# A change to a kernel

A Trainium2 kernel in raw Bass. Each change is traced through the code before it is run; then its result is given, and at the end why.

## The inputs

From the reference program:

~~~python
kernel_name = 'mk_flamingo_gated_d2_seqx_r8_7ef913'
~~~

The reference program's inputs, by name, type and shape:

~~~text
x: float32 [8, 256, 128]
ctx_768: float32 [8, 512, 96]
g_xattn: float32 [2]
g_ffn: float32 [2]
L0_xattn_Wq: float32 [128, 512]
L0_xattn_Wk: float32 [96, 512]
L0_xattn_Wv: float32 [96, 512]
L0_xattn_Wo: float32 [512, 128]
L0_xattn_bo: float32 [128]
L0_ffn_W_qkv: float32 [128, 384]
L0_ffn_b_qkv: float32 [384]
L0_ffn_W_gate: float32 [128, 8]
L0_ffn_b_gate: float32 [8]
L0_ffn_W_experts: float32 [8, 128, 128]
L0_ffn_b_experts: float32 [8, 128]
L1_xattn_Wq: float32 [128, 128]
L1_xattn_bq: float32 [128]
L1_xattn_Wkv: float32 [96, 256]
L1_xattn_bkv: float32 [256]
L1_xattn_Wo: float32 [128, 128]
L1_xattn_bo: float32 [128]
L1_ffn_router_w: float32 [8, 128]
L1_ffn_expert_weights: float32 [8, 128, 128]
~~~

## The kernel

This version passes the check below. Parts that the changes do not touch are left out, as marked.

~~~python
from contextlib import ExitStack
import numpy as np
import concourse.bass as bass
from concourse import mybir
ALU = mybir.AluOpType
ACT = mybir.ActivationFunctionType
AX = mybir.AxisListType
F32 = mybir.dt.float32
BF16 = mybir.dt.bfloat16
U32 = mybir.dt.uint32
P = 128
BATCH, SEQ, KV, CD = 8, 256, 512, 96
QT = SEQ // P
XH, XD = 8, 64
H8, D8 = 16, 8
NPAIR = H8 // 2
NE = 8
KROWS = 6 * D8
MROWS = KROWS + 2
EPS = 1e-5
KEYS = {"F": SEQ, "B": KV}
SLOTS = {"X": 4, "F": 4, "B": 7}
BANKS = 8
HOP, OUT, LAND = .07, .18, 2.0
class Plan:
    def __init__(self):
        self.jobs, self.line, self.wide, self.drain = {}, {}, {}, {}
    def job(self, engine, s, name, b, k, busy, *after):
        key = engine, s, name, b, k
        before = self.line.get((engine, s, name))
        self.jobs[key] = busy, after + ((before,) if before else ())
        self.line[engine, s, name] = key
    def fill(self, engine, wide, s, name, b, k, busy, drain, pe=(), own=()):
        self.wide[s, name, b, k] = wide
        self.drain[s, name, b, k] = engine
        self.job("PE", s, name, b, k, busy, *pe)
        self.job(engine, s, name, b, k, drain, ("PE", s, name, b, k), *own)
def plan_norm(p, s, b, source, last_use):
    p.job("DVE", s, "ls", b, 0, 1.1, source, ("DVE", s, "xh", b - 1, 0))
    p.job("POOL", s, "rs", b, 0, 1.0, ("DVE", s, "ls", b, 0))
    p.job("DVE", s, "xh", b, 0, .85, ("POOL", s, "rs", b, 0), ("PE", s, "ln", b - 1, 0))
    p.fill("DVE", 0, s, "ln", b, 0, .25, .43, [("DVE", s, "xh", b, 0)], last_use)
# ... lines 43 to 70 left out
def plan_gate(p, s, b, busy):
    p.fill("DVE", 0, s, "gate", b, 0, .25, .85, [("DVE", s, "ln", b, 0)], [("DVE", s, "gx", b - 1, len(busy) - 1)])
    p.job("ACT", s, "gx", b, 0, .25, ("DVE", s, "gate", b, 0))
    for k, us in enumerate(busy):
        p.job("DVE", s, "gx", b, k, us, ("ACT", s, "gx", b, 0), ("DVE", s, "moe", b - 1, 3), ("POOL", s, "fin", b - 1, 0))
def plan_moe(p, s, b, last, old):
    for k in range(4):
        freed = "POOL", s, "moe", b - (k < 2), (k - 2) % 4
        p.fill("DVE", 0, s, "moe", b, k, .9, .69, [("DVE", s, "ln", b, 0)], [("DVE", s, "gx", b, last), freed])
        p.job("POOL", s, "moe", b, k, 1.65 if k % 2 else 1.2, ("DVE", s, "moe", b, k))
    p.job("POOL", s, "fin", b, 0, 1.7, ("POOL", s, "moe", b, 3), old)
def plan_stack(p, s, b, busy, writes, source, old):
    p.job("DVE", s, "sp", b, 0, busy, source)
    p.job("SP", s, "sw", b, 0, .4 * writes, ("DVE", s, "sp", b, 0), ("SP", s, "sr", b - 1, 0))
    p.job("SP", s, "sr", b, 0, 2.8 if s == "F" else 1.4, ("SP", s, "sw", b, 0), old)
def plan_attend(p, s, b, stacked, v, units, old):
    n = KEYS[s] // P
    maxima = H8 * n // 4
    for k in range(maxima):
        p.fill("DVE", 1, s, "mx8", b, k, .35, 1.25, stacked, [("DVE", s, "mT8", b - 1, 0)])
    p.fill("DVE", 0, s, "mT8", b, 0, .25, .85, [("DVE", s, "mx8", b, maxima - 1)], [("SP", s, "mw", b - 1, 0)])
    p.job("SP", s, "mw", b, 0, .35, ("DVE", s, "mT8", b, 0), ("SP", s, "mr", b - 1, 0))
    p.job("SP", s, "mr", b, 0, 1.25, ("SP", s, "mw", b, 0), ("PE", s, "e8", b - 1, units - 1))
    for k in range(units):
        g = units * b + k - SLOTS[s]
        p.fill("ACT", 1, s, "e8", b, k, .4, 1.03, [("SP", s, "mr", b, 0)], [("PE", s, "pv8", g // units, g % units // n)])
    for k in range(4):
        p.fill("ACT", 0, s, "pv8", b, k, .6 * n, .39, [("ACT", s, "e8", b, n * (k + 1) - 1), v], [("PE", s, "oT", b - 1, 1)])
    for k in range(QT):
        p.fill("DVE", 0, s, "oT", b, k, .5, .95 if s == "F" else .58, [("ACT", s, "pv8", b, 3)], old)
def plan_f(p, b):
    plan_norm(p, "F", b, ("DVE", "X", "out", b, 0), [("PE", "F", "moe", b - 1, 3)])
    p.fill("ACT", 0, "F", "qk", b, 0, 1.0, 1.95, [("DVE", "F", "ln", b, 0)], [("SP", "F", "sw", b - 1, 0)])
    plan_gate(p, "F", b, (1.2, .9, 1.1))
    plan_stack(p, "F", b, 1.85, 6, ("ACT", "F", "qk", b, 0), ("PE", "F", "e8", b - 1, NPAIR - 1))
    p.fill("DVE", 0, "F", "v8", b, 0, .5, .43, [("DVE", "F", "ln", b, 0)], [("PE", "F", "pv8", b - 1, 3)])
    plan_moe(p, "F", b, 2, ("DVE", "F", "oT", b - 1, 1))
    p.fill("DVE", 0, "F", "wT", b, 0, .25, .4, [("DVE", "F", "gx", b, 2)])
    p.fill("DVE", 0, "F", "wb", b, 0, .45, .49, [("DVE", "F", "wT", b, 0)], [("POOL", "F", "fin", b, 0)])
    plan_attend(p, "F", b, [("SP", "F", "sr", b, 0)], ("DVE", "F", "v8", b, 0), NPAIR,
                [("DVE", "F", "wb", b, 0), ("POOL", "B", "xb", b - 1, 0), ("DVE", "B", "xh", b - 1, 0)])
def plan_k(p, b):
    p.job("SP", "K", "ctx", b, 0, .4, ("PE", "K", "kk", b - 1, 0), ("PE", "K", "vv", b - 1, 1))
    p.fill("ACT", 0, "K", "kk", b, 0, 1.0, 1.4, [("SP", "K", "ctx", b, 0)], [("SP", "K", "sw", b - 1, 0)])
    plan_stack(p, "K", b, 1.85, 3, ("ACT", "K", "kk", b, 0), ("PE", "B", "e8", b - 1, 2 * NPAIR - 1))
    for k in range(2):
        p.fill("DVE", 0, "K", "vv", b, k, .5, .43, [("SP", "K", "ctx", b, 0)], [("PE", "B", "pv8", b - 1, 3)])
def plan_b(p, b):
    plan_norm(p, "B", b, ("DVE", "F", "oT", b, 1), [("PE", "B", "qk", b - 1, 0)])
    p.job("POOL", "B", "xb", b, 0, .75, ("DVE", "F", "oT", b, 1), ("DVE", "B", "out8", b - 1, 0))
    p.fill("DVE", 0, "B", "qk", b, 0, .5, 1.0, [("DVE", "B", "ln", b, 0)], [("SP", "B", "sw", b - 1, 0)])
    plan_stack(p, "B", b, 1.35, 3, ("DVE", "B", "qk", b, 0), ("PE", "B", "e8", b - 1, 2 * NPAIR - 1))
    plan_attend(p, "B", b, [("SP", "K", "sr", b, 0), ("SP", "B", "sr", b, 0)], ("DVE", "K", "vv", b, 1), 2 * NPAIR,
                [("DVE", "B", "aT", b - 1, 0)])
    p.fill("DVE", 0, "B", "aT", b, 0, .25, .43, [("DVE", "B", "oT", b, 1)], [("DVE", "B", "out8", b - 1, 0)])
    p.fill("DVE", 0, "B", "out8", b, 0, .5, .49, [("DVE", "B", "aT", b, 0)], [("POOL", "B", "xb", b, 0), ("POOL", "C", "fin", b - 1, 0)])
def plan_c(p, b):
    plan_norm(p, "C", b, ("DVE", "B", "out8", b, 0), [("PE", "C", "moe", b - 1, 3)])
    plan_gate(p, "C", b, (1.2, .9, .9, 1.6))
    plan_moe(p, "C", b, 3, ("SP", "C", "out", b - 1, 0))
    p.job("SP", "C", "out", b, 0, .43, ("POOL", "C", "fin", b, 0))
def longest_ways(jobs):
    later = {key: [] for key in jobs}
    for key, (_, after) in jobs.items():
        for a in after:
# ... lines 136 to 147 left out
def slack(key):
    return OUT if key[0] == "PE" else LAND if key[0] == "SP" else 0.
def free_banks(wide, bank_free, now):
    if wide:
        i = min(range(0, BANKS, 2), key=lambda i: (max(now, bank_free[i], bank_free[i + 1]), -bank_free[i] - bank_free[i + 1]))
        return max(bank_free[i], bank_free[i + 1]), (i, i + 1)
    i = min(range(BANKS), key=lambda i: (max(now, bank_free[i]), -bank_free[i ^ 1], i))
    return bank_free[i], (i,)
def schedule():
# ... lines 157 to 168 left out
    over, before, order = {}, {}, {e: [] for e in free}
    for _ in range(len(jobs)):
# ... lines 171 to 187 left out
        e, fill = key[0], key[1:]
# ... lines 189 to 201 left out
        for a in later[key]:
            left[a] -= 1
            at[a] = max(at[a], over[key] + HOP * (a[0] != e))
            if left[a] == 0:
                could[a[0]].append(a)
    return order, bank_of, before, p.drain, over
ORDER, BANK, FORMER, DRAIN, OVER = schedule()
FULL_AT, DONE_AT = {}, {}
for n, fill in enumerate(ORDER["PE"]):
    FULL_AT[fill] = n + 1
for e in ("ACT", "DVE"):
    for fill in ORDER[e]:
        if DRAIN.get(fill) == e:
            DONE_AT[fill] = 1 + sum(DRAIN[other] == e for other in DONE_AT)
COUNTS = {
    "X": dict(xin=16, ctx=16, mv=1, rstd=1, xh=1, xb=1, ctb=1, mw=16, mr=16, psum=XH, pch=XH, vch=XH // 2 + 1),
    "F": dict(mv=1, rstd=1, xh=1, split=1, sw=6 * 16, sr=4 * 16, lg=1, eg=1, w=1, used=4, fin=1, mw=16, mr=32,
              xm=2, pch=8, vch=14),
    "K": dict(ctx=16, split=1, sw=3 * 16, sr=2 * 16, vch=2),
    "B": dict(mv=1, rstd=1, xh=1, xb=1, split=1, sw=3 * 16, sr=2 * 16, mw=16, mr=32, pch=1, vch=6),
    "C": dict(mv=1, rstd=1, xh=1, lg=1, eg=1, w=1, used=4, fin=1, out=16, pch=8, vch=15),
}
class Waiter:
    def __init__(self, engine):
        self.engine, self.passed = engine, {}
    def wait_ge(self, sem, value):
        if value > self.passed.get(sem.name, 0):
            self.passed[sem.name] = value
            self.engine.wait_ge(sem, value)
def build(nc, a, out):
    ctx = ExitStack()
    with ctx:
        def sb(name, shape, dt=F32):
            return ctx.enter_context(nc.sbuf_tensor(name, shape, dt))
        def dram(name, shape, dt):
            return nc.dram_tensor(name, shape, dt, kind="Internal").ap()
        def sem(name):
            return ctx.enter_context(nc.semaphore(name))
# ... lines 240 to 249 left out
        wk8 = {"F": sb("wk8F", [P, P]), "B": sb("wk8B", [CD, P])}
        wv8 = {"F": sb("wv8F", [P, P]), "B": sb("wv8B", [CD, P])}
# ... lines 252 to 257 left out
        be = sb("be", [NE, P])
        nhalf = sb("nhalf", [P, QT])
        wg["C"], we["C"] = wg["B"], we["B"]
        def per(streams, name, shape, dt=F32):
            return {s: sb(name + s, shape, dt) for s in streams}
        xin = sb("xin", [P, QT, P])
        x1 = {"F": sb("x1", [P, QT, P]), "C": sb("x3", [P, QT, P])}
# ... lines 265 to 267 left out
        xb = per("XB", "xb", [P, QT, P])
        st6 = per("XFBC", "st6", [P, QT, 6])
        mv = per("XFBC", "mv", [P, QT, 2])
        ve = per("XFBC", "ve", [P, QT])
        rstd = per("XFBC", "rstd", [P, QT])
        xh = per("XFBC", "xh", [P, QT, P])
# ... lines 274 to 288 left out
        qk = {s: sb("qk" + s, [P, width[s]]) for s in "FKB"}
        parts = {s: sb("parts" + s, [P, 3, width[s]], BF16) for s in "FKB"}
        q8 = {s: sb("q8" + s, [P, NPAIR, SEQ], BF16) for s in "FB"}
        k8 = {s: sb("k8" + s, [P, NPAIR, KEYS[s]], BF16) for s in "FB"}
        v8 = {s: sb("v8" + s, [P, KEYS[s] // P, H8, 32]) for s in "FB"}
        mx8 = per("FB", "mx8", [P, QT, H8])
# ... lines 295 to 299 left out
        lg = per("FC", "lg", [P, QT, NE])
        nm = per("FC", "nm", [P, QT])
        eg = per("FC", "eg", [P, QT, NE])
# ... lines 303 to 316 left out
        fin = per("FC", "fin", [P, QT, P])
        mrow_d = dram("mrow_d", [XH, SEQ], F32)
        q_d = {s: dram("q_d" + s, [6, P, SEQ], BF16) for s in "FB"}
        k_d = {"F": dram("k_dF", [6, P, SEQ], BF16), "K": dram("k_dK", [6, P, KV], BF16)}
        m2_d = {s: dram("m2_d" + s, [2, H8, SEQ], BF16) for s in "FB"}
        psum = ctx.enter_context(nc.psum_tensor("psum", [P, BANKS, 512], F32))
        full = sem("full")
        done = {"ACT": sem("act_done"), "DVE": sem("dve_done")}
        S = {s: {n: sem(n + s) for n in COUNTS[s]} for s in COUNTS}
        w_first, w_loaded, c_set, tanh_done, bias_done = sem("w_first"), sem("w_loaded"), sem("c_set"), sem("tanh_done"), sem("bias_done")
        fold_ps, fold_ev = sem("fold_ps"), sem("fold_ev")
        def bank(s, name, b, k):
            i = BANK[s, name, b, k]
            wide = name in ("qp", "vp", "e", "e8", "mx", "mx8")
            return psum[:, i:i + 1 + wide, :].rearrange("p o n -> p (o n)")
        def is_full(s, name, b, k=0):
            return full, FULL_AT.get((s, name, b, k), 0)
        def is_done(s, name, b, k=0):
            fill = s, name, b, k
            return done[DRAIN[fill]] if fill in DRAIN else full, DONE_AT.get(fill, 0)
        def up_to(s, n, b, k):
            return S[s][n], b * COUNTS[s][n] + k
        def after(s, n, b):
            return S[s][n], (b + 1) * COUNTS[s][n]
# ... lines 341 to 354 left out
        W_FIRST, W_LOADS = 16 * len(first), 16 * len(loads)
        MEMSETS = 7
        FIRST_STAGES = "X"
        @block.sync
        def _(engine):
            sp = Waiter(engine)
            def load_x(b):
                sp.wait_ge(*after("X", "xh", b - 1))
                sp.wait_ge(*after("X", "xb", b - 1))
                engine.dma_start(xin[:], a["x"][b:b + 1].rearrange("o (t p) n -> p (o t) n", p=P)).then_inc(S["X"]["xin"], 16)
            def load_ctx(s, b):
                if s == "X":
                    sp.wait_ge(*after("X", "ctb", b - 1))
                    sp.wait_ge(*is_full("X", "vp", b - 1, 1))
                    sp.wait_ge(*is_full("X", "e", b - 1, XH - 1))
                else:
                    sp.wait_ge(*is_full("K", "kk", b - 1))
                    sp.wait_ge(*is_full("K", "vv", b - 1, 1))
                engine.dma_start(cT[s][0:CD], a["ctxT"][b:b + 1].rearrange("o c t -> (o c) t")).then_inc(S[s]["ctx"], 16)
            def store_parts(s, b):
                sp.wait_ge(*after(s, "split", b))
                sp.wait_ge(*after(s, "sr", b - 1))
                if s != "K":
                    for j, n in ((0, 3), (3, 2), (5, 1)):
                        engine.dma_start(q_d[s][j:j + n].rearrange("t p n -> p t n"), parts[s][:, 0:n, 0:SEQ]).then_inc(S[s]["sw"], 16)
                if s != "B":
                    k0, keys = (SEQ, SEQ) if s == "F" else (0, KV)
                    for t, (j, n) in enumerate(((0, 3), (3, 2), (5, 1))):
                        engine.dma_start(k_d[s][j:j + n].rearrange("t p n -> p t n"),
                                         parts[s][:, t:t + 1, k0:k0 + keys].broadcast_to([P, n, keys])).then_inc(S[s]["sw"], 16)
            def load_parts(s, b):
                sp.wait_ge(*after(s, "sw", b))
                to = "F" if s == "F" else "B"
                sp.wait_ge(*is_full(to, "e8", b - 1, NPAIR * KEYS[to] // SEQ - 1))
                for i in range(2):
                    r = 64 * i
                    if s != "K":
                        engine.dma_start(q8[s][r:r + KROWS], q_d[s].rearrange("j (d p i) n -> i (j d) p n", i=2, p=NPAIR)[i])\
                            .then_inc(S[s]["sr"], 16)
                    if s != "B":
                        engine.dma_start(k8[to][r:r + KROWS], k_d[s].rearrange("j (d p i) n -> i (j d) p n", i=2, p=NPAIR)[i])\
                            .then_inc(S[s]["sr"], 16)
            load_x(0)
            for dst, src in first:
                engine.dma_start(dst, src).then_inc(w_first, 16)
            sp.wait_ge(c_set, 1)
            load_ctx("X", 0)
            for dst, src in loads:
                engine.dma_start(dst, src).then_inc(w_loaded, 16)
            sp.wait_ge(c_set, MEMSETS)
            for s, name, b, k in ORDER["SP"]:
                if name == "xin" and b > 0:
                    load_x(b)
                elif name == "ctx" and (s, b) != ("X", 0):
                    load_ctx(s, b)
                elif name == "sw":
                    store_parts(s, b)
                elif name == "sr":
                    load_parts(s, b)
                elif (s, name) == ("X", "mw"):
                    sp.wait_ge(*is_done("X", "mT", b))
                    sp.wait_ge(*after("X", "mr", b - 1))
                    engine.dma_start(mrow_d, mrow[:]).then_inc(S["X"]["mw"], 16)
                elif (s, name) == ("X", "mr"):
                    sp.wait_ge(*after("X", "mw", b))
                    sp.wait_ge(*is_full("X", "e", b - 1, XH - 1))
                    engine.dma_start(qA[CD:CD + 1], mrow_d.rearrange("(o h) n -> o h n", o=1)).then_inc(S["X"]["mr"], 16)
                elif name == "mw":
                    sp.wait_ge(*is_done(s, "mT8", b))
                    sp.wait_ge(*after(s, "mr", b - 1))
                    engine.dma_start(m2_d[s].rearrange("t h n -> h t n"), m2[s][:]).then_inc(S[s]["mw"], 16)
                elif name == "mr":
                    sp.wait_ge(*after(s, "mw", b))
                    sp.wait_ge(*is_full(s, "e8", b - 1, NPAIR * KEYS[s] // SEQ - 1))
                    for i in range(2):
                        engine.dma_start(q8[s][64 * i + KROWS:64 * i + MROWS],
                                         m2_d[s].rearrange("t (p i) n -> i t p n", i=2)[i]).then_inc(S[s]["mr"], 16)
                elif name == "out":
                    sp.wait_ge(*after("C", "fin", b))
                    engine.dma_start(out[b:b + 1].rearrange("o (t p) n -> p (o t) n", p=P), fin["C"][:]).then_inc(S["C"]["out"], 16)
            sp.wait_ge(*after("C", "out", BATCH - 1))
        @block.tensor
        def _(engine):
            pe, mm, transpose = Waiter(engine), nc.tensor.matmul, nc.tensor.transpose
            pe.wait_ge(w_first, W_FIRST)
            for h in range(XH):
                fold = mm(psum[:, h // 4, (h % 4) * P:(h % 4) * P + CD], wqT[:, h, :], wkT[:, h, :], start=True, stop=True)
            fold.then_inc(fold_ps, 1)
            pe.wait_ge(fold_ev, 2)
            for s, name, b, k in ORDER["PE"]:
# ... lines 445 to 451 left out
                if name == "ln":
                    pe.wait_ge(*after(s, "xh", b))
                    for t in range(QT):
                        last = transpose(ps[:, t * P:(t + 1) * P], xh[s][:, t, :], ident[:])
# ... lines 456 to 459 left out
                elif name == "vp":
                    pe.wait_ge(*after("X", "ctx", b))
                    for j in range(2):
                        c = 2 * k + j
# ... lines 464 to 473 left out
                elif name == "e":
                    pe.wait_ge(*after("X", "mr", b))
                    pe.wait_ge(*is_done("X", "qp", b, k // 4))
                    for c in range(KV // P):
                        last = mm(ps[:, c * SEQ:(c + 1) * SEQ], cT["X"][:, c * P:(c + 1) * P], qA[:, k, :], start=True, stop=True)
                elif name == "pv":
                    pe.wait_ge(*is_done("X", "e", b, 2 * k + 1))
                    pe.wait_ge(*is_done("X", "vp", b, 1))
                    for c in range(KV // P):
                        for i in range(2):
                            h = 2 * k + i
                            mm(ps[64 * i:64 * i + 64, 0:SEQ], vX[:, c, h * XD:(h + 1) * XD],
                               prob[s][h % SLOTS[s]][:, c * SEQ:(c + 1) * SEQ], start=(c == 0), stop=(c == KV // P - 1))
                    pe.wait_ge(*up_to("X", "psum", b, 2 * k + 2))
                    for i in range(2):
                        last = mm(ps[64 * i:64 * i + 64, SEQ:2 * SEQ], ones[:], psum_k[(2 * k + i) % 4][:], start=True, stop=True)
# ... lines 490 to 501 left out
                elif name == "kk":
                    pe.wait_ge(*after("K", "ctx", b))
                    last = mm(ps[:, 0:KV], wk8["B"][:], cT["K"][0:CD, :], start=True, stop=True)
                elif name in ("v8", "vv"):
                    if s == "F":
                        pe.wait_ge(*is_done("F", "ln", b))
                    else:
                        pe.wait_ge(*after("K", "ctx", b))
                    for j in range(2):
                        c = 2 * k + j
                        tok = xT["F"][:, c * P:(c + 1) * P] if s == "F" else cT["K"][0:CD, c * P:(c + 1) * P]
                        last = mm(ps[:, j * P:(j + 1) * P], tok, wv8["F" if s == "F" else "B"][:], start=True, stop=True)
                elif name == "gate":
                    pe.wait_ge(*is_done(s, "ln", b))
                    for t in range(QT):
                        last = mm(ps[:, t * NE:(t + 1) * NE], xT[s][:, t * P:(t + 1) * P], wg[s][:], start=True, stop=True)
                elif name == "moe":
                    t, f = divmod(k, 2)
                    pe.wait_ge(*is_done(s, "ln", b))
                    last = mm(ps, xT[s][:, t * P:(t + 1) * P], we[s][:, f * 512:(f + 1) * 512], start=True, stop=True)
                elif name == "mx8":
                    pe.wait_ge(*after(s, "sr", b))
                    if s == "F":
                        for t in range(QT):
                            for i in range(2):
                                o = 2 * SEQ * i + SEQ * t
                                last = mm(ps[:, o:o + SEQ], q8[s][64 * i:64 * i + KROWS, k, t * P:(t + 1) * P],
                                          k8[s][64 * i:64 * i + KROWS, k, :], start=True, stop=True)
                    else:
                        pe.wait_ge(*after("K", "sr", b))
                        p, t = divmod(k, QT)
                        for i in range(2):
                            last = mm(ps[:, KV * i:KV * (i + 1)], q8[s][64 * i:64 * i + KROWS, p, t * P:(t + 1) * P],
                                      k8[s][64 * i:64 * i + KROWS, p, :], start=True, stop=True)
                elif name == "mT8":
                    pe.wait_ge(*is_done(s, "mx8", b, NPAIR * KEYS[s] // SEQ - 1))
                    for t in range(QT):
                        last = transpose(ps[0:H8, t * P:(t + 1) * P], mx8[s][:, t, :], ident[:])
                elif name == "wT":
                    pe.wait_ge(*after(s, "w", b))
                    for t in range(QT):
                        last = transpose(ps[0:NE, t * P:(t + 1) * P], w[s][:, t, :], ident[:])
                elif name == "wb":
                    pe.wait_ge(*is_done("F", "wT", b))
                    for t in range(QT):
                        last = mm(ps[:, t * P:(t + 1) * P], wT[:, t * P:(t + 1) * P], be[:], start=True, stop=True)
                elif name == "e8":
                    pe.wait_ge(*after(s, "mr", b))
                    p, c0 = (k, 0) if s == "F" else (k // 2, 2 * (k % 2))
                    for c in range(2):
# ... lines 552 to 555 left out
                elif name == "pv8":
                    n = KEYS[s] // P
                    pe.wait_ge(*is_done(s, "e8", b, n * (k + 1) - 1))
                    pe.wait_ge(*(is_done("F", "v8", b) if s == "F" else is_done("K", "vv", b, 1)))
                    for c in range(n):
                        for i in range(4):
# ... lines 562 to 580 left out
        def _(engine):
# ... lines 582 to 588 left out
            for s, name, b, k in ORDER["ACT"]:
                if s not in FIRST_STAGES:
                    act.wait_ge(w_loaded, W_LOADS)
                if name == "gx":
                    act.wait_ge(*after(s, "lg", b))
                    nc.scalar.activation(eg[s][:], lg[s][:], ACT.Exp).then_inc(S[s]["eg"], 1)
                    continue
                if name == "cb":
                    act.wait_ge(*after("X", "ctx", b))
                    act.wait_ge(*is_full("X", "mx", b - 1, XH - 1))
                    nc.scalar.activation(cTb[:], cT["X"][0:CD, :], ACT.Copy).then_inc(S["X"]["ctb"], 1)
# ... lines 600 to 616 left out
                elif name in ("qk", "kk"):
                    act.wait_ge(*after(s, "sw", b - 1))
                    for n, j in ((SEQ, 0), (SEQ, 1)) if s == "F" else ((KV, 1),):
                        at = slice(j * SEQ, j * SEQ + n) if s == "F" else slice(0, n)
# ... lines 621 to 624 left out
                elif name == "e8":
                    units = NPAIR * KEYS[s] // SEQ
                    g = units * b + k - SLOTS[s]
                    act.wait_ge(*is_full(s, "pv8", g // units, g % units // (KEYS[s] // P)))
                    nc.scalar.activation(prob[s][(units * b + k) % SLOTS[s]][:], ps, ACT.Exp, scale=float(D8) ** -0.5).then_inc(done["ACT"], 1)
                elif name == "pv8":
                    act.wait_ge(*is_full(s, "oT", b - 1, 1))
                    nc.scalar.activation(oU[s][:, k, :], ps[:, 0:SEQ], ACT.Copy).then_inc(done["ACT"], 1)
        @block.vector
        def _(engine):
            dve = Waiter(engine)
            links = {s: 0 for s in COUNTS}
            def link(s, ins):
                links[s] += 1
                ins.then_inc(S[s]["vch"], 1)
                dve.wait_ge(S[s]["vch"], links[s])
            def row(t):
                return t.rearrange("p (t o) -> p t o", o=1).broadcast_to([P, QT, NE])
            def gate_weights(s, b, k):
                if k == 0:
                    dve.wait_ge(*after(s, "eg", b))
                    link(s, nc.vector.tensor_reduce(sg[s][:], eg[s][:], AX.X, ALU.add))
                    link(s, nc.vector.reciprocal(sg[s][:], sg[s][:]))
# ... lines 648 to 665 left out
                else:
                    dve.wait_ge(*after("C", "fin", b - 1))
                    link(s, nc.vector.tensor_tensor(w[s][:], w0[s][:], w1[s][:], ALU.add))
                    link(s, nc.vector.tensor_reduce(ts[:], w[s][:], AX.X, ALU.add))
# ... lines 670 to 672 left out
                    link(s, nc.vector.tensor_tensor(wp[:], w[s][:], pr[s][:], ALU.mult))
                    nc.vector.tensor_reduce(cb[:], wp[:], AX.X, ALU.add).then_inc(S[s]["w"], 1)
            for s, name, b, k in ORDER["DVE"]:
                if s not in FIRST_STAGES:
                    dve.wait_ge(w_loaded, W_LOADS)
                    dve.wait_ge(c_set, MEMSETS)
                if name == "ls":
# ... lines 680 to 691 left out
                    for t in range(QT):
                        last = nc.vector.bn_aggr(mv[s][:, t, :], st6[s][:, t, :])
                    last.then_inc(S[s]["mv"], 1)
                    continue
                if name == "xh":
                    dve.wait_ge(*after(s, "rstd", b))
                    dve.wait_ge(*is_full(s, "ln", b - 1))
                    for t in range(QT):
                        last = nc.vector.tensor_scalar(xh[s][:, t, :], source[s][:, t, :], mv[s][:, t, 0:1], rstd[s][:, t:t + 1],
                                                       ALU.subtract, ALU.mult)
                    last.then_inc(S[s]["xh"], 1)
                    continue
                if name == "sp":
                    dve.wait_ge(*is_done(s, "kk" if s == "K" else "qk", b))
                    link(s, nc.vector.tensor_tensor(qk[s][:], qk[s][:], parts[s][:, 0, :], ALU.subtract))
                    link(s, nc.vector.tensor_copy(parts[s][:, 1, :], qk[s][:]))
                    nc.vector.tensor_tensor(parts[s][:, 2, :], qk[s][:], parts[s][:, 1, :], ALU.subtract).then_inc(S[s]["split"], 1)
                    continue
                if name == "gx":
# ... lines 711 to 716 left out
                if name == "ln":
                    if s == "X":
                        dve.wait_ge(*is_full("X", "qp", b - 1, 1))
                    else:
                        dve.wait_ge(*is_full(s, "qk" if s == "B" else "moe", b - 1, 0 if s == "B" else 3))
                        if s == "F":
                            dve.wait_ge(*is_full("F", "qk", b - 1))
                            dve.wait_ge(*is_full("F", "v8", b - 1))
                    nc.vector.tensor_copy(xT[s][:], ps[:, 0:SEQ]).then_inc(drained, 1)
                elif name == "qk":
                    dve.wait_ge(*after("B", "sw", b - 1))
                    nc.vector.tensor_scalar(parts[s][:, 0, :], ps[:, 0:SEQ], bq8[s][:, 0:1], None, ALU.add)
                    nc.vector.tensor_scalar(qk[s][:], ps[:, 0:SEQ], bq8[s][:, 0:1], None, ALU.add).then_inc(drained, 1)
                elif name == "mx":
                    dve.wait_ge(*is_full("X", "mT", b - 1))
                    nc.vector.tensor_reduce(mxA[:, :, k], ps.rearrange("p (t n) -> p t n", t=QT), AX.X, ALU.max,
                                            negate=True).then_inc(drained, 1)
                elif name == "mT":
                    dve.wait_ge(*after("X", "mw", b - 1))
                    nc.vector.tensor_copy(mrow[:], ps[0:XH, 0:SEQ]).then_inc(drained, 1)
                elif name == "pv":
# ... lines 738 to 741 left out
                elif name in ("out", "out8"):
                    dve.wait_ge(*after(s, "xb", b))
                    dve.wait_ge(*after("F" if s == "X" else "C", "fin", b - 1))
                    dve.wait_ge(*after("F" if s == "X" else "C", "xh", b - 1))
                    nc.vector.scalar_tensor_tensor(out=x1["F" if s == "X" else "C"][:], in0=tiles,
                                                   scalar=gates[:, 0:1] if s == "X" else gates[:, 1:2], in1=xb[s][:],
                                                   op0=ALU.mult, op1=ALU.add).then_inc(drained, 1)
                elif name == "wb":
                    dve.wait_ge(*after("F", "fin", b))
                    nc.vector.scalar_tensor_tensor(out=fin[s][:], in0=tiles, scalar=gates[:, 2:3], in1=fin[s][:],
                                                   op0=ALU.mult, op1=ALU.add).then_inc(drained, 1)
                elif name == "oT":
# ... lines 754 to 760 left out
                    if s == "F":
                        dve.wait_ge(*is_done("F", "oT", b, k))
                        dve.wait_ge(*is_done("F", "wb", b))
                        dve.wait_ge(*after("B", "xb", b - 1))
                        dve.wait_ge(*after("B", "xh", b - 1))
                        nc.vector.scalar_tensor_tensor(out=xmid[:, k, :], in0=att[s][:, k, :], scalar=gates[:, 2:3],
                                                       in1=fin["F"][:, k, :], op0=ALU.mult, op1=ALU.add).then_inc(S["F"]["xm"], 1)
                elif name == "aT":
                    dve.wait_ge(*is_full("B", "out8", b - 1))
                    nc.vector.tensor_copy(attT[:], ps[:, 0:SEQ]).then_inc(drained, 1)
                elif name in ("v8", "vv"):
                    to = "F" if s == "F" else "B"
                    dve.wait_ge(*is_full(to, "pv8", b - 1, 3))
                    nc.vector.tensor_tensor(
                        v8[to][:, 2 * k:2 * k + 2, :, 0:D8],
# ... lines 776 to 778 left out
                elif name == "gate":
# ... lines 780 to 787 left out
                    link(s, nc.vector.tensor_reduce(nm[s][:], lg[s][:], AX.X, ALU.max, negate=True))
                    nc.vector.tensor_tensor(lg[s][:], lg[s][:], row(nm[s][:]), ALU.add).then_inc(S[s]["lg"], 1)
                elif name == "wT":
                    dve.wait_ge(*is_full("F", "wb", b - 1))
                    nc.vector.tensor_copy(wT[:], ps[0:NE, 0:SEQ]).then_inc(drained, 1)
                elif name == "moe":
                    t, f = divmod(k, 2)
                    dve.wait_ge(*after(s, "w", b))
                    dve.wait_ge(*up_to(s, "used", b, k - 1))
                    nc.vector.tensor_tensor(
                        prod[s][k % 2][:].rearrange("p (e n) -> p e n", e=4), ps.rearrange("p (e n) -> p e n", e=4),
                        w[s][:, t, 4 * f:4 * f + 4].rearrange("p (e o) -> p e o", o=1).broadcast_to([P, 4, P]),
                        ALU.mult).then_inc(drained, 1)
                elif name == "mx8":
                    dve.wait_ge(*is_full(s, "mT8", b - 1))
                    if s == "F":
                        nc.vector.tensor_reduce(mx8[s][:, :, 2 * k:2 * k + 2].rearrange("p t i -> p i t"),
                                                ps.rearrange("p (i t n) -> p i t n", i=2, t=QT), AX.X, ALU.max,
                                                negate=True).then_inc(drained, 1)
                    else:
                        p, t = divmod(k, QT)
                        nc.vector.tensor_reduce(mx8[s][:, t, 2 * p:2 * p + 2], ps.rearrange("p (i n) -> p i n", i=2), AX.X, ALU.max,
                                                negate=True).then_inc(drained, 1)
                elif name == "mT8":
                    dve.wait_ge(*after(s, "mw", b - 1))
                    link(s, nc.vector.tensor_copy(m2[s][:, 0, :], ps[0:H8, 0:SEQ]))
                    nc.vector.tensor_tensor(m2[s][:, 1, :], ps[0:H8, 0:SEQ], m2[s][:, 0, :], ALU.subtract).then_inc(drained, 1)
        @block.gpsimd
        def _(engine):
            pool = Waiter(engine)
            links = {s: 0 for s in COUNTS}
            def link(s, ins):
                links[s] += 1
                ins.then_inc(S[s]["pch"], 1)
                pool.wait_ge(S[s]["pch"], links[s])
            for tile in (cT["X"], ones, cT["K"], k8["F"], k8["B"], v8["F"], v8["B"]):
                engine.memset(tile[:], 1.0).then_inc(c_set, 1)
# ... lines 825 to 830 left out
            for s, name, b, k in ORDER["POOL"]:
                if name == "rs":
                    pool.wait_ge(*after(s, "mv", b))
                    if s in "XFBC":
                        link("X", engine.tensor_scalar(ve[s][:], mv[s][:, :, 1], EPS, None, ALU.add))
                    engine.tensor_tensor(rstd[s][:], ve[s][:], nhalf[:], ALU.pow).then_inc(S[s]["rstd"], 1)
                elif name == "xb":
                    if s == "X":
# ... lines 839 to 843 left out
                    engine.tensor_tensor(xb[s][:], source[s][:], bo[s][:].rearrange("p (o n) -> p o n", o=1)
                                         .broadcast_to([P, QT, P]), ALU.add).then_inc(S[s]["xb"], 1)
                elif name == "e":
                    pool.wait_ge(*is_done("X", "e", b, k))
                    g = XH * b + k - 4
                    pool.wait_ge(*is_full("X", "pv", g // XH, g % XH // 2))
                    pool.wait_ge(*up_to("X", "psum", b, k))
                    p = prob[s][k % SLOTS[s]]
                    link("X", engine.tensor_tensor(half[:], p[:, 0:2 * SEQ], p[:, 2 * SEQ:], ALU.add))
                    engine.tensor_tensor(psum_k[k % 4][:], half[:, 0:SEQ], half[:, SEQ:], ALU.add).then_inc(S["X"]["psum"], 1)
                elif name == "moe":
# ... lines 855 to 857 left out
                    link("X", engine.tensor_tensor(pr_[:, 0:2 * P], pr_[:, 0:2 * P], pr_[:, 2 * P:], ALU.add))
                    if f == 0:
                        engine.tensor_tensor(acc[s][:, t, :], pr_[:, 0:P], pr_[:, P:2 * P], ALU.add).then_inc(S[s]["used"], 1)
                    else:
                        link("X", engine.tensor_tensor(pr_[:, 0:P], pr_[:, 0:P], pr_[:, P:2 * P], ALU.add))
                        pool.wait_ge(*up_to(s, "used", b, k))
                        engine.tensor_tensor(acc[s][:, t, :], acc[s][:, t, :], pr_[:, 0:P], ALU.add).then_inc(S[s]["used"], 1)
                elif name == "fin":
                    pool.wait_ge(*after(s, "used", b))
                    pool.wait_ge(*after(s, "w", b))
                    if s == "F":
                        link("X", engine.tensor_scalar(acc[s][:], acc[s][:], gates[:, 2:3], None, ALU.mult))
                        pool.wait_ge(*after("F", "xm", b - 1))
                    else:
                        for t in range(QT):
                            last = engine.tensor_scalar(acc[s][:, t, :], acc[s][:, t, :], cb[:, t:t + 1], gates[:, 3:4],
                                                        ALU.add, ALU.mult)
                        link("X", last)
                        pool.wait_ge(*after("C", "out", b - 1))
                    engine.tensor_tensor(fin[s][:], acc[s][:], x1[s][:], ALU.add).then_inc(S[s]["fin"], 1)
def kernel(**inputs):
    import concourse.bacc as bacc
    from concourse.bass_utils import run_bass_kernel_spmd
    g = {k: np.asarray(v) for k, v in inputs.items()}
    def dh(m):
        return m.reshape(m.shape[:-1] + (H8, D8)).swapaxes(-1, -2).reshape(m.shape)
    wqkv, bqkv = g["L0_ffn_W_qkv"], g["L0_ffn_b_qkv"]
    wkv, bkv = g["L1_xattn_Wkv"], g["L1_xattn_bkv"]
    arrays = {
        "x": g["x"], "ctxT": g["ctx_768"].transpose(0, 2, 1), "g_xattn": g["g_xattn"], "g_ffn": g["g_ffn"],
        "ident": np.eye(P, dtype=np.float32),
        "iota": np.tile(np.arange(NE, dtype=np.float32), (P, 1)),
        "wqT": g["L0_xattn_Wq"].reshape(P, XH, XD).transpose(2, 1, 0),
        "wkT": g["L0_xattn_Wk"].reshape(CD, XH, XD).transpose(2, 1, 0),
        "wvx": g["L0_xattn_Wv"], "wox": g["L0_xattn_Wo"].reshape(XH // 2, P, P).transpose(1, 0, 2),
        "boX": g["L0_xattn_bo"], "boB": g["L1_xattn_bo"],
        "wq8F": dh(wqkv[:, :P]), "wk8F": dh(wqkv[:, P:2 * P]), "wv8F": wqkv[:, 2 * P:],
        "bq8F": dh(bqkv[:2 * P].reshape(2, P)).T, "bv8F": bqkv[2 * P:],
        "wq8B": dh(g["L1_xattn_Wq"]), "wk8B": dh(wkv[:, :P]), "wv8B": wkv[:, P:],
        "bq8B": np.stack([dh(g["L1_xattn_bq"]), dh(bkv[:P])], axis=1), "bv8B": bkv[P:],
# ... lines 898 to 903 left out
    handles = {k[3:]: nc.dram_tensor(k, v.shape, mybir.dt.from_np(v.dtype), kind="ExternalInput").ap()
               for k, v in arrays.items()}
    out = nc.dram_tensor("out", (BATCH, SEQ, P), F32, kind="ExternalOutput").ap()
# ... lines 907 to 910 left out
~~~

## The check

Each version is built for the chip and then run in the instruction-level simulator with its race detector on. The run must end, and the outputs must be finite and agree with the reference within bounds. A version can fail by a data race, a semaphore race, a deadlock, NaN or inf, wrong values, a read of memory that it has not written, or a refusal by the build. The simulator fills memory that was never written with NaN and refuses most reads of bytes that still belong to an earlier tile.

## Change 1, to the kernel above

~~~diff
--- before.py
+++ after.py
@@ -81,13 +81,14 @@
     p.job("POOL", s, "fin", b, 0, 1.7, ("POOL", s, "moe", b, 3), old)
 def plan_stack(p, s, b, busy, writes, source, old):
     p.job("DVE", s, "sp", b, 0, busy, source)
-    p.job("SP", s, "sw", b, 0, .4 * writes, ("DVE", s, "sp", b, 0), ("SP", s, "sr", b - 1, 0))
-    p.job("SP", s, "sr", b, 0, 2.8 if s == "F" else 1.4, ("SP", s, "sw", b, 0), old)
+    p.job("SP", s, "sw", b, 0, .4 * writes, ("DVE", s, "sp", b, 0), ("SP", s, "sr", b - 1, 1))
+    for k in range(2):
+        p.job("SP", s, "sr", b, k, 2.6 if s == "F" else 1.3, ("SP", s, "sw", b, 0), ("PE", *old, b - 1, (4 if s == "F" else 8) * k + 3 + 4 * (s != "F")))
 def plan_attend(p, s, b, stacked, v, units, old):
     n = KEYS[s] // P
     maxima = H8 * n // 4
     for k in range(maxima):
-        p.fill("DVE", 1, s, "mx8", b, k, .35, 1.25, stacked, [("DVE", s, "mT8", b - 1, 0)])
+        p.fill("DVE", 1, s, "mx8", b, k, .35, 1.25, [("SP", x, "sr", b, 2 * k // maxima) for x in stacked], [("DVE", s, "mT8", b - 1, 0)])
     p.fill("DVE", 0, s, "mT8", b, 0, .25, .85, [("DVE", s, "mx8", b, maxima - 1)], [("SP", s, "mw", b - 1, 0)])
     p.job("SP", s, "mw", b, 0, .35, ("DVE", s, "mT8", b, 0), ("SP", s, "mr", b - 1, 0))
     p.job("SP", s, "mr", b, 0, 1.25, ("SP", s, "mw", b, 0), ("PE", s, "e8", b - 1, units - 1))
@@ -102,25 +103,25 @@
     plan_norm(p, "F", b, ("DVE", "X", "out", b, 0), [("PE", "F", "moe", b - 1, 3)])
     p.fill("ACT", 0, "F", "qk", b, 0, 1.0, 1.95, [("DVE", "F", "ln", b, 0)], [("SP", "F", "sw", b - 1, 0)])
     plan_gate(p, "F", b, (1.2, .9, 1.1))
-    plan_stack(p, "F", b, 1.85, 6, ("ACT", "F", "qk", b, 0), ("PE", "F", "e8", b - 1, NPAIR - 1))
+    plan_stack(p, "F", b, 1.85, 6, ("ACT", "F", "qk", b, 0), ("F", "e8"))
     p.fill("DVE", 0, "F", "v8", b, 0, .5, .43, [("DVE", "F", "ln", b, 0)], [("PE", "F", "pv8", b - 1, 3)])
     plan_moe(p, "F", b, 2, ("DVE", "F", "oT", b - 1, 1))
     p.fill("DVE", 0, "F", "wT", b, 0, .25, .4, [("DVE", "F", "gx", b, 2)])
     p.fill("DVE", 0, "F", "wb", b, 0, .45, .49, [("DVE", "F", "wT", b, 0)], [("POOL", "F", "fin", b, 0)])
-    plan_attend(p, "F", b, [("SP", "F", "sr", b, 0)], ("DVE", "F", "v8", b, 0), NPAIR,
+    plan_attend(p, "F", b, "F", ("DVE", "F", "v8", b, 0), NPAIR,
                 [("DVE", "F", "wb", b, 0), ("POOL", "B", "xb", b - 1, 0), ("DVE", "B", "xh", b - 1, 0)])
 def plan_k(p, b):
     p.job("SP", "K", "ctx", b, 0, .4, ("PE", "K", "kk", b - 1, 0), ("PE", "K", "vv", b - 1, 1))
     p.fill("ACT", 0, "K", "kk", b, 0, 1.0, 1.4, [("SP", "K", "ctx", b, 0)], [("SP", "K", "sw", b - 1, 0)])
-    plan_stack(p, "K", b, 1.85, 3, ("ACT", "K", "kk", b, 0), ("PE", "B", "e8", b - 1, 2 * NPAIR - 1))
+    plan_stack(p, "K", b, 1.85, 3, ("ACT", "K", "kk", b, 0), ("B", "e8"))
     for k in range(2):
         p.fill("DVE", 0, "K", "vv", b, k, .5, .43, [("SP", "K", "ctx", b, 0)], [("PE", "B", "pv8", b - 1, 3)])
 def plan_b(p, b):
     plan_norm(p, "B", b, ("DVE", "F", "oT", b, 1), [("PE", "B", "qk", b - 1, 0)])
     p.job("POOL", "B", "xb", b, 0, .75, ("DVE", "F", "oT", b, 1), ("DVE", "B", "out8", b - 1, 0))
     p.fill("DVE", 0, "B", "qk", b, 0, .5, 1.0, [("DVE", "B", "ln", b, 0)], [("SP", "B", "sw", b - 1, 0)])
-    plan_stack(p, "B", b, 1.35, 3, ("DVE", "B", "qk", b, 0), ("PE", "B", "e8", b - 1, 2 * NPAIR - 1))
-    plan_attend(p, "B", b, [("SP", "K", "sr", b, 0), ("SP", "B", "sr", b, 0)], ("DVE", "K", "vv", b, 1), 2 * NPAIR,
+    plan_stack(p, "B", b, 1.35, 3, ("DVE", "B", "qk", b, 0), ("B", "e8"))
+    plan_attend(p, "B", b, "KB", ("DVE", "K", "vv", b, 1), 2 * NPAIR,
                 [("DVE", "B", "aT", b - 1, 0)])
     p.fill("DVE", 0, "B", "aT", b, 0, .25, .43, [("DVE", "B", "oT", b, 1)], [("DVE", "B", "out8", b - 1, 0)])
     p.fill("DVE", 0, "B", "out8", b, 0, .5, .49, [("DVE", "B", "aT", b, 0)], [("POOL", "B", "xb", b, 0), ("POOL", "C", "fin", b - 1, 0)])
@@ -215,10 +216,10 @@
             DONE_AT[fill] = 1 + sum(DRAIN[other] == e for other in DONE_AT)
 COUNTS = {
     "X": dict(xin=16, ctx=16, mv=1, rstd=1, xh=1, xb=1, ctb=1, mw=16, mr=16, psum=XH, pch=XH, vch=XH // 2 + 1),
-    "F": dict(mv=1, rstd=1, xh=1, split=1, sw=6 * 16, sr=4 * 16, lg=1, eg=1, w=1, used=4, fin=1, mw=16, mr=32,
+    "F": dict(mv=1, rstd=1, xh=1, split=1, sw=6 * 16, sr0=4 * 16, sr1=4 * 16, lg=1, eg=1, w=1, used=4, fin=1, mw=16, mr=32,
               xm=2, pch=8, vch=14),
-    "K": dict(ctx=16, split=1, sw=3 * 16, sr=2 * 16, vch=2),
-    "B": dict(mv=1, rstd=1, xh=1, xb=1, split=1, sw=3 * 16, sr=2 * 16, mw=16, mr=32, pch=1, vch=6),
+    "K": dict(ctx=16, split=1, sw=3 * 16, sr0=2 * 16, sr1=2 * 16, vch=2),
+    "B": dict(mv=1, rstd=1, xh=1, xb=1, split=1, sw=3 * 16, sr0=2 * 16, sr1=2 * 16, mw=16, mr=32, pch=1, vch=6),
     "C": dict(mv=1, rstd=1, xh=1, lg=1, eg=1, w=1, used=4, fin=1, out=16, pch=8, vch=15),
 }
 class Waiter:
@@ -373,7 +374,7 @@
                 engine.dma_start(cT[s][0:CD], a["ctxT"][b:b + 1].rearrange("o c t -> (o c) t")).then_inc(S[s]["ctx"], 16)
             def store_parts(s, b):
                 sp.wait_ge(*after(s, "split", b))
-                sp.wait_ge(*after(s, "sr", b - 1))
+                sp.wait_ge(*after(s, "sr1", b - 1))
                 if s != "K":
                     for j, n in ((0, 3), (3, 2), (5, 1)):
                         engine.dma_start(q_d[s][j:j + n].rearrange("t p n -> p t n"), parts[s][:, 0:n, 0:SEQ]).then_inc(S[s]["sw"], 16)
@@ -382,18 +383,21 @@
                     for t, (j, n) in enumerate(((0, 3), (3, 2), (5, 1))):
                         engine.dma_start(k_d[s][j:j + n].rearrange("t p n -> p t n"),
                                          parts[s][:, t:t + 1, k0:k0 + keys].broadcast_to([P, n, keys])).then_inc(S[s]["sw"], 16)
-            def load_parts(s, b):
+            def load_parts(s, b, k):
                 sp.wait_ge(*after(s, "sw", b))
                 to = "F" if s == "F" else "B"
-                sp.wait_ge(*is_full(to, "e8", b - 1, NPAIR * KEYS[to] // SEQ - 1))
+                sp.wait_ge(*is_full(to, "e8", b - 1, NPAIR * KEYS[to] // SEQ // 2 * (k + 1) - 1))
+                pairs = slice(NPAIR // 2 * k, NPAIR // 2 * (k + 1))
                 for i in range(2):
-                    r = 64 * i
+                    rows = slice(64 * i, 64 * i + KROWS)
                     if s != "K":
-                        engine.dma_start(q8[s][r:r + KROWS], q_d[s].rearrange("j (d p i) n -> i (j d) p n", i=2, p=NPAIR)[i])\
-                            .then_inc(S[s]["sr"], 16)
+                        engine.dma_start(q8[s][rows, pairs, :].rearrange("r p n -> r (p n)"),
+                                         q_d[s].rearrange("j (i d p) n -> i d j p n", i=2, p=NPAIR)[i, :, :, pairs]
+                                         .rearrange("d j p n -> d j (p n)")).then_inc(S[s][f"sr{k}"], 16)
                     if s != "B":
-                        engine.dma_start(k8[to][r:r + KROWS], k_d[s].rearrange("j (d p i) n -> i (j d) p n", i=2, p=NPAIR)[i])\
-                            .then_inc(S[s]["sr"], 16)
+                        engine.dma_start(k8[to][rows, pairs, :].rearrange("r p n -> r (p n)"),
+                                         k_d[s].rearrange("j (i d p) n -> i d j p n", i=2, p=NPAIR)[i, :, :, pairs]
+                                         .rearrange("d j p n -> d j (p n)")).then_inc(S[s][f"sr{k}"], 16)
             load_x(0)
             for dst, src in first:
                 engine.dma_start(dst, src).then_inc(w_first, 16)
@@ -410,7 +414,7 @@
                 elif name == "sw":
                     store_parts(s, b)
                 elif name == "sr":
-                    load_parts(s, b)
+                    load_parts(s, b, k)
                 elif (s, name) == ("X", "mw"):
                     sp.wait_ge(*is_done("X", "mT", b))
                     sp.wait_ge(*after("X", "mr", b - 1))
@@ -428,7 +432,7 @@
                     sp.wait_ge(*is_full(s, "e8", b - 1, NPAIR * KEYS[s] // SEQ - 1))
                     for i in range(2):
                         engine.dma_start(q8[s][64 * i + KROWS:64 * i + MROWS],
-                                         m2_d[s].rearrange("t (p i) n -> i t p n", i=2)[i]).then_inc(S[s]["mr"], 16)
+                                         m2_d[s].rearrange("t (i p) n -> i t p n", i=2)[i]).then_inc(S[s]["mr"], 16)
                 elif name == "out":
                     sp.wait_ge(*after("C", "fin", b))
                     engine.dma_start(out[b:b + 1].rearrange("o (t p) n -> p (o t) n", p=P), fin["C"][:]).then_inc(S["C"]["out"], 16)
@@ -520,7 +524,7 @@
                     pe.wait_ge(*is_done(s, "ln", b))
                     last = mm(ps, xT[s][:, t * P:(t + 1) * P], we[s][:, f * 512:(f + 1) * 512], start=True, stop=True)
                 elif name == "mx8":
-                    pe.wait_ge(*after(s, "sr", b))
+                    pe.wait_ge(*after(s, f"sr{2 * k // (NPAIR * KEYS[s] // SEQ)}", b))
                     if s == "F":
                         for t in range(QT):
                             for i in range(2):
@@ -528,8 +532,8 @@
                                 last = mm(ps[:, o:o + SEQ], q8[s][64 * i:64 * i + KROWS, k, t * P:(t + 1) * P],
                                           k8[s][64 * i:64 * i + KROWS, k, :], start=True, stop=True)
                     else:
-                        pe.wait_ge(*after("K", "sr", b))
                         p, t = divmod(k, QT)
+                        pe.wait_ge(*after("K", f"sr{2 * p // NPAIR}", b))
                         for i in range(2):
                             last = mm(ps[:, KV * i:KV * (i + 1)], q8[s][64 * i:64 * i + KROWS, p, t * P:(t + 1) * P],
                                       k8[s][64 * i:64 * i + KROWS, p, :], start=True, stop=True)
@@ -801,12 +805,12 @@
                 elif name == "mx8":
                     dve.wait_ge(*is_full(s, "mT8", b - 1))
                     if s == "F":
-                        nc.vector.tensor_reduce(mx8[s][:, :, 2 * k:2 * k + 2].rearrange("p t i -> p i t"),
+                        nc.vector.tensor_reduce(mx8[s][:].rearrange("p t (i q) -> p i t q", i=2)[:, :, :, k],
                                                 ps.rearrange("p (i t n) -> p i t n", i=2, t=QT), AX.X, ALU.max,
                                                 negate=True).then_inc(drained, 1)
                     else:
                         p, t = divmod(k, QT)
-                        nc.vector.tensor_reduce(mx8[s][:, t, 2 * p:2 * p + 2], ps.rearrange("p (i n) -> p i n", i=2), AX.X, ALU.max,
+                        nc.vector.tensor_reduce(mx8[s][:, t, :].rearrange("p (i q) -> p i q", i=2)[:, :, p], ps.rearrange("p (i n) -> p i n", i=2), AX.X, ALU.max,
                                                 negate=True).then_inc(drained, 1)
                 elif name == "mT8":
                     dve.wait_ge(*after(s, "mw", b - 1))
@@ -880,7 +884,7 @@
     from concourse.bass_utils import run_bass_kernel_spmd
     g = {k: np.asarray(v) for k, v in inputs.items()}
     def dh(m):
-        return m.reshape(m.shape[:-1] + (H8, D8)).swapaxes(-1, -2).reshape(m.shape)
+        return np.moveaxis(m.reshape(m.shape[:-1] + (NPAIR, 2, D8)), -3, -1).reshape(m.shape)
     wqkv, bqkv = g["L0_ffn_W_qkv"], g["L0_ffn_b_qkv"]
     wkv, bkv = g["L1_xattn_Wkv"], g["L1_xattn_bkv"]
     arrays = {
~~~

### Trace

1. Hunks, in order.
 - `plan_stack`: two `sr` jobs per batch; `sw` follows `sr` 1 of the batch before.
 - `plan_attend`: `mx8` depends on the half it reads.
 - `plan_f`, `plan_k`, `plan_b`: new arguments.
 - `COUNTS`: semaphore `sr` becomes `sr0` and `sr1`.
 - `store_parts`: waits `sr1` only.
 - `load_parts`: takes `k`, loads half the pairs of `q8`/`k8`, with new row order.
 - SP loop: passes `k`; `mr` reads `m2_d` as `(i p)`.
 - PE `mx8`: waits on one half.
 - DVE `mx8`: output columns reordered.
 - `dh`: weight columns reordered.

2. Plan keys. `H8` is 16, so `NPAIR` is 8; F has 8 `e8` units, B has 16. The formula gives F 4k+3, so 3 and 7; otherwise 8k+7, so 7 and 15. `("PE", *old, b - 1, ...)` yields keys such as `("PE","F","e8",b-1,3)`, which `fill` creates. `maxima` is 8 for F and 16 for B; `2 * k // maxima` changes at k=4 and k=8. Iterating "KB" gives both streams. `schedule` and `longest_ways` are partly left out; the keys fit.

3. Does the head layout stay consistent? Old column was d·16+p·2+i. New `dh` reshapes to (p, i, d) and moves p last, so column = i·64+d·8+p, matching `"j (i d p) n"`. Biases pass through the same `dh`; on `bqkv[:2 * P].reshape(2, P)` axis -3 is still p. Head 2p+i remains pair p, half i, so the value weights keep their meaning.

4. Row order of the loads. Source i has dims d=8, j=6, then four pairs merged with n: 1024 elements for Q and F keys, 2048 for B keys. Pair stride equals the row length n, so `(p n)` merges. Destination is 48 rows by the same length. Row becomes d·6+j instead of j·8+d, for q and k alike; contraction over 48 rows is unchanged by a common permutation. The two operands have equal element counts but shapes [48, m] and [8, 6, m]. Whether the builder insists on equal ranks is not printed, and the Trainium skill does not say. On the SBUF side dim 0 alone steps partitions, as the skill's SBUF page demands.

5. Maxima. F unit k writes `"p t (i q) -> p i t q"` at q=k, shape [128, 2, 2], matching the reduced i, t. B unit (p, t) writes columns p and 8+p of row t. After eight pairs all 16 columns are filled. The transpose puts row i·8+p in `m2`, and `"t (i p) n -> i t p n"` reads it back into rows 48 and 49. No column is left unwritten before `mT8`, whose wait is the last `mx8`.

6. PE waits on the halves. F: k=0 and 3 wait `sr0`, k=4 and 7 wait `sr1`. B: k=0 to 7 `sr0`, k=8 to 15 `sr1`; for K, p=0 to 3 is `sr0`, 4 to 7 `sr1`. Pair k (F) or p (B) lies in the half waited for. F adds 4·16=64 to each semaphore, K and B 2·16=32, equal to `COUNTS`. `e8` waits `mr`, which follows `mT8` and so every `mx8`; both halves are covered.

7. Can a half be overwritten too early? `load_parts` k=0 waits for `e8` 3 (F) or 7 (B) of b-1, the last reader of pairs 0 to 3; k=1 waits for 7 or 15. Matmuls complete in program order per the skill's TensorE page, and `mx8` of b-1 precedes `e8`. The SBUF side holds. `sr0` of b is issued only after `mx8` of b-1 consumed the former total, so increments of two batches cannot meet one wait.

8. `store_parts` now reads `sp.wait_ge(*after(s, "sr1", b - 1))`. It rewrites `q_d`/`k_d`, which both halves of the previous batch read. Old `sr` counted all loads; now the `sr0` loads of b-1 have no count in this wait. Is their completion learned another way? The only waiters on `sr0` are PE `mx8` units. For F and B, `split` of b on DVE depends on later-stage work; for B, `sp` of b follows output of the F stage of b, and the DVE order around `mx8` of b-1 gives a likely path.

9. K has no such dependence. K batch 0: `ctx`, `kk`, `sp`, `sw`, then `sr` 0 and `sr` 1, needing no `e8` at b=-1. K batch 1: `ctx` needs only `kk` and `vv` of batch 0; `kk` needs `sw` 0; `sp` needs `kk`; `sw` needs `sp` and `sr` 1 of batch 0. None of these needs a B `mx8`. B `mx8` of batch 0 comes after X and F of batch 0, with 64 X heads before it. So a list schedule can place `sw` of K batch 1 before any B `mx8`; the chosen order is in left-out lines.

10. With that order, SP waits `split` 2, `sr1` of K at 32, and issues three writes of `k_dK`. The two `sr0` loads read `k_dK` rows for pairs 0 to 3. `split` of batch 1 comes through DVE, ACT `kk` and PE `kk`, none of which waited `sr0`. No semaphore connects the reads to the writes.

11. Does queue order close it? All four loads are issued by SP. The skill's DMA page says completion is not FIFO per issuing engine, but also that, within one queue of one SDMA engine, a later descriptor's completion means an earlier one has finished reading. Both halves have the same shapes, so they use the same engines, and on silicon the read side may be covered. The page still names the completion semaphore as the ordering an author has. A detector that orders DMAs by semaphores alone sees an unordered read and write of DRAM.

12. Weighing. Layout, counts and SBUF hazards close. The unequal ranks in step 4 remain a small build risk. The strongest finding is the dropped wait on `sr0` before `k_dK` is rewritten, open unless the queue's read order is credited or the schedule runs `mx8` first. The forecast is a data race on `k_dK`, with a pass as a substantial alternative.

Verdict before the run: it fails with a data race (chance of passing: 42 in 100).

### Result

The version passed the check.

## Why change 1 passed

A near version failed with a semaphore race:

~~~text
SemaphoreRace: PE (I-890) waits for semaphore $120 srF >= 64, which can be met by SP (I-127) (incremented it to 16), SP (I-128) (incremented it to 32), SP (I-129) (incremented it to 48), SP (I-130) (incremented it to 64) and also by SP (I-131) (incremented it to 80), SP (I-132) (incremented it to 96), SP (I-133) (incremented it to 112), SP (I-134) (incremented it to 128): on hardware the wait may pass after either.
~~~

From that version to this one:

~~~diff
--- before.py
+++ after.py
@@ -217,8 +217,8 @@
 COUNTS = {
     "X": dict(xin=16, ctx=16, mv=1, rstd=1, xh=1, xb=1, ctb=1, mw=16, mr=16, psum=XH, pch=XH, vch=XH // 2 + 1),
-    "F": dict(mv=1, rstd=1, xh=1, split=1, sw=6 * 16, sr=8 * 16, lg=1, eg=1, w=1, used=4, fin=1, mw=16, mr=32,
+    "F": dict(mv=1, rstd=1, xh=1, split=1, sw=6 * 16, sr0=4 * 16, sr1=4 * 16, lg=1, eg=1, w=1, used=4, fin=1, mw=16, mr=32,
               xm=2, pch=8, vch=14),
-    "K": dict(ctx=16, split=1, sw=3 * 16, sr=4 * 16, vch=2),
-    "B": dict(mv=1, rstd=1, xh=1, xb=1, split=1, sw=3 * 16, sr=4 * 16, mw=16, mr=32, pch=1, vch=6),
+    "K": dict(ctx=16, split=1, sw=3 * 16, sr0=2 * 16, sr1=2 * 16, vch=2),
+    "B": dict(mv=1, rstd=1, xh=1, xb=1, split=1, sw=3 * 16, sr0=2 * 16, sr1=2 * 16, mw=16, mr=32, pch=1, vch=6),
     "C": dict(mv=1, rstd=1, xh=1, lg=1, eg=1, w=1, used=4, fin=1, out=16, pch=8, vch=15),
 }
@@ -375,5 +375,5 @@
             def store_parts(s, b):
                 sp.wait_ge(*after(s, "split", b))
-                sp.wait_ge(*after(s, "sr", b - 1))
+                sp.wait_ge(*after(s, "sr1", b - 1))
                 if s != "K":
                     for j, n in ((0, 3), (3, 2), (5, 1)):
@@ -394,9 +394,9 @@
                         engine.dma_start(q8[s][rows, pairs, :].rearrange("r p n -> r (p n)"),
                                          q_d[s].rearrange("j (i d p) n -> i d j p n", i=2, p=NPAIR)[i, :, :, pairs]
-                                         .rearrange("d j p n -> d j (p n)")).then_inc(S[s]["sr"], 16)
+                                         .rearrange("d j p n -> d j (p n)")).then_inc(S[s][f"sr{k}"], 16)
                     if s != "B":
                         engine.dma_start(k8[to][rows, pairs, :].rearrange("r p n -> r (p n)"),
                                          k_d[s].rearrange("j (i d p) n -> i d j p n", i=2, p=NPAIR)[i, :, :, pairs]
-                                         .rearrange("d j p n -> d j (p n)")).then_inc(S[s]["sr"], 16)
+                                         .rearrange("d j p n -> d j (p n)")).then_inc(S[s][f"sr{k}"], 16)
             load_x(0)
             for dst, src in first:
@@ -525,5 +525,5 @@
                     last = mm(ps, xT[s][:, t * P:(t + 1) * P], we[s][:, f * 512:(f + 1) * 512], start=True, stop=True)
                 elif name == "mx8":
-                    pe.wait_ge(*up_to(s, "sr", b, COUNTS[s]["sr"] // 2 * (1 + 2 * k // (NPAIR * KEYS[s] // SEQ))))
+                    pe.wait_ge(*after(s, f"sr{2 * k // (NPAIR * KEYS[s] // SEQ)}", b))
                     if s == "F":
                         for t in range(QT):
@@ -534,5 +534,5 @@
                     else:
                         p, t = divmod(k, QT)
-                        pe.wait_ge(*up_to("K", "sr", b, COUNTS["K"]["sr"] // 2 * (1 + 2 * p // NPAIR)))
+                        pe.wait_ge(*after("K", f"sr{2 * p // NPAIR}", b))
                         for i in range(2):
                             last = mm(ps[:, KV * i:KV * (i + 1)], q8[s][64 * i:64 * i + KROWS, p, t * P:(t + 1) * P],
~~~

The easiest place to break is the count that tells PE that one half of `q8`/`k8` has landed. For F, each half issues four loads of 16. The near version put both halves on `sr`, with `sr=8 * 16` and a first wait of `COUNTS[s]["sr"] // 2`, which is 64. Its message says that `srF >= 64` can be met by SP I-127 to I-130 and also by I-131 to I-134. The skill's DMA page gives the same hazard: completions of a later DMA on a shared semaphore can fill an earlier wait while some data is still missing.

Here `.then_inc(S[s][f"sr{k}"], 16)` counts halves apart. `mx8` waits for `sr0` (k = 0 to 3) or `sr1` (4 to 7), 64 per batch, so only that half's four loads can fill the wait. K and B do the same with 32. Loads of the next batch wait for `e8` of the batch before, which follows `mr`, `mT8` and every `mx8`; two batches therefore cannot mix in one count.

The deciding rule, that where a wait counts DMAs' increments, an increment which it did not count must be ordered after the wait or after the increments that it counted, is the one behind the message.

The trace in hindsight. The forecast was wrong. Step 6 checked the counts and step 7 excluded mixing of batches, but no step asked whether the two halves of one batch could fill one wait. That is the risk which `f"sr{k}"` closes.

Steps 8 to 10 made `sp.wait_ge(*after(s, "sr1", b - 1))` the main fault. Step 10's "No semaphore connects the reads to the writes" holds, the queue's order apart, only for the order that it assumes: SP waits in program order, and in another order an earlier `sp.wait_ge(*is_done(s, "mT8", b))` for B would imply `sr0`; the order that was built is not printed. Step 9's "64 X heads" is false: `XH, XD = 8, 64` gives 8 heads of width 64.

Step 11 already held the answer for the chip and set it aside. Both halves have equal shapes on SP's queue, so they likely use the same engines (8, from source dim 8 and destination 48). The DMA page says that a later completion there means the earlier reads have finished, which is all a rewrite of `k_dK` needs. Whether the schedule or this order satisfied the detector is not shown by the pass. The rank worry of step 4 did not come true.

To carry over. When one group of DMAs is split so that a consumer can start on the first part, check that each part has its own semaphore, or that the later part's increments are ordered after the wait or after the first part's increments. For source buffers rewritten afterwards, ask whether the loads' read order on one queue of each DMA engine already protects them.
